# A change to a kernel

A Trainium2 kernel in raw Bass. Each change is traced through the code before it is run; then its result is given, and at the end why.

## The inputs

From the reference program:

~~~python
kernel_name = 'mk_sandwich_d2_jaxref_r8_8ca83f'
~~~

The reference program's inputs, by name, type and shape:

~~~text
L0_attn_hidden_states: float32 [16, 512, 128]
L0_attn_Wq: float32 [128, 128]
L0_attn_Wk: float32 [128, 128]
L0_attn_Wv: float32 [128, 128]
L0_attn_Wb: float32 [4, 128]
L0_attn_conv_q: float32 [128, 4]
L0_attn_conv_k: float32 [128, 4]
L0_attn_conv_v: float32 [128, 4]
L0_attn_fir_s: float32 [4, 32, 3]
L0_attn_fir_m: float32 [4, 32, 15]
L0_attn_fir_l: float32 [4, 32, 63]
L0_attn_gate_w: float32 [4, 5, 128]
L0_attn_gate_b: float32 [4, 5]
L0_attn_log_temp: float32 [4, 1]
L0_attn_eps_param: float32 [4, 1]
L0_attn_norm_w: float32 [32]
L0_attn_Wo: float32 [128, 128]
L0_ffn_g1: float32 [128]
L0_ffn_be1: float32 [128]
L0_ffn_mix_w: float32 [128, 128]
L0_ffn_mix_b: float32 [128]
L0_ffn_g2: float32 [128]
L0_ffn_be2: float32 [128]
L0_ffn_router_w: float32 [128, 8]
L0_ffn_w1: float32 [8, 128, 512]
L0_ffn_b1: float32 [8, 512]
L0_ffn_w2: float32 [8, 512, 128]
L0_ffn_b2: float32 [8, 128]
L1_attn_gamma: float32 [128]
L1_attn_wq: float32 [128, 128]
L1_attn_wk: float32 [128, 128]
L1_attn_wv: float32 [128, 128]
L1_attn_wa: float32 [128, 128]
L1_attn_wg: float32 [128, 128]
L1_attn_wo: float32 [128, 128]
L1_ffn_W1: float32 [128, 512]
L1_ffn_b1: float32 [512]
L1_ffn_quantum_phases: float32 [512]
L1_ffn_quantum_weights_real: float32 [512]
L1_ffn_quantum_weights_imag: float32 [512]
L1_ffn_W2: float32 [512, 128]
L1_ffn_b2: float32 [128]
~~~

## The kernel

This version passes the check below. Parts that the changes do not touch are left out, as marked.

~~~python
import concourse.bass as bass
from concourse import mybir
from contextlib import ExitStack
FP32 = mybir.dt.float32
ALU = mybir.AluOpType
ACT = mybir.ActivationFunctionType
AX = mybir.AxisListType
BATCH, SEQ, D = 16, 512, 128
P = 128
TPS = SEQ // P
NT = BATCH * TPS
H, DH = 4, 32
# ... lines 13 to 15 left out
TAPS = 4
# ... lines 17 to 19 left out
NGATE = 5
NE, FF = 8, 512
FC = FF // P
PADW = 2 * WIN + WIN - 1
class Chain:
    def __init__(self, eng, sem, turn=0, per_turn=0, start=0, waits=None):
        self.sem_of_waits = waits
        self.eng, self.sem, self.base, self.per_turn, self.n = eng, sem, turn * per_turn, per_turn, start
    def __call__(self, ins):
        self.n += 1
        ins.then_inc(self.sem, 1)
        self.eng.wait_ge(self.sem, self.base + self.n)
    def apart(self, ins):
        self(ins)
        self.eng.sem_inc(self.sem_of_waits, 1)
    def end(self):
        assert self.n == self.per_turn, (self.n, self.per_turn)
def wait_apart(eng, sem, value, waits):
    eng.wait_ge(sem, value)
    eng.sem_inc(waits, 1)
def tensors(nc, ctx, tag):
    ctx.callback(nc.all_engine_barrier)
    def sb(name, shape, dt=FP32):
        return ctx.enter_context(nc.sbuf_tensor(f"{tag}_{name}", shape, dt))
    def pb(name, shape, dt=FP32):
        return ctx.enter_context(nc.psum_tensor(f"{tag}_{name}", shape, dt))
    def sem(name):
        held = ctx.enter_context(nc.semaphore(f"{tag}_{name}"))
        ctx.callback(nc.gpsimd.sem_clear, held)
        return held
    return sb, pb, sem
def heads(ap):
    return ap.rearrange("p t (h d) -> p (t h) d", h=H)
def flat(ap):
    return ap.rearrange("p t d -> p (t d)")
def nth(i, u, n, of, side=2):
    return i * (side * of) + (side * n + u + 1)
def one(ap):
    return ap.rearrange("p a n -> p (a n)")
def over(ap, n):
    return ap.unsqueeze(2).to_broadcast([ap.shape[0], ap.shape[1], n])
def row_norm(dve, src, dst, mv, rstd):
    for t in range(TPS):
        ins = dve.tensor_scalar(dst[t], src[t], mv[:, t, 0:1], rstd[:, t:t + 1], ALU.subtract, ALU.mult)
    return ins
def tiles_of(ap):
    return [ap[:, t, :] for t in range(TPS)]
def pair_stats(dve, link, srcs, st, mv, ready):
    for u in range(len(srcs)):
        for t, x in enumerate(srcs[u]()):
            ins = dve.bn_stats(st[u][:, t, :], x)
        link.apart(ins)
        for t in range(TPS):
            ins = dve.bn_aggr(mv[u][:, t, :], st[u][:, t, :])
        ins.then_inc(ready, 1)
def row_stats(dve, link, x, st, mv):
    for t in range(TPS):
        ins = dve.bn_stats(st[:, t, :], x[:, t, :])
        if t == TPS - 1:
            link.apart(ins)
    for t in range(TPS):
        last = dve.bn_aggr(mv[:, t, :], st[:, t, :])
    return last
def delta_inputs(nc, x, w, scr, res):
    with ExitStack() as ctx:
        sb, pb, sem = tensors(nc, ctx, "di")
        two = lambda name, shape: [sb(f"{name}{u}", shape) for u in range(2)]
        wq, wk, wv = (sb(n, [D, D]) for n in ("wq", "wk", "wv"))
        wg = sb("wg", [D, H * NGATE + H])
        taps = sb("taps", [D, 3, TAPS])
        gate_b = sb("gate_b", [P, H * NGATE])
        log_temp = sb("log_temp", [P, H])
        mhalf = sb("mhalf", [P, H * TPS])
        lower = sb("lower", [P, CH])
        upper = sb("upper", [P, CH])
        zrow = sb("zrow", [P, D])
        st, mv, rstd = two("st", [P, TPS, 6]), two("mv", [P, TPS, 2]), two("rstd", [P, TPS])
        xn, xnT = two("xn", [P, TPS, D]), two("xnT", [D, SEQ])
        conv = [two(f"conv{n}", [D, SEQ]) for n in range(3)]
        kact, vact = two("kact", [D, SEQ]), two("vact", [D, SEQ])
# ... lines 100 to 106 stand in the diff
        am, at = two("am", [P, H, TPS, CH]), two("at", [P, H, TPS, CH])
        TAP = (1, 0, 2)
        A = [pb(f"A{u}", [P, 4, 512]) for u in range(2)]
        loaded, consts, x_first, x_rest, x_in, stored, zst, lt, own = (
            sem(n) for n in ("loaded", "consts", "x_first", "x_rest", "x_in", "stored", "zst", "lt", "own"))
# ... lines 112 to 121 stand in the diff
        PAIRS = BATCH // 2
        STORES = 7 * 2
        CONSTS = 6 + 2 * CPT + 1 + H
        SS = 128
        per_head = lambda ap: ap.rearrange("p (g d) -> p g d", d=DH)
        @block.sync
        def _(sp):
            sp.dma_start(X[:, 0:2 * TPS, :], x[0:2, :, :].rearrange("b (t p) d -> p (b t) d", p=P)).then_inc(x_first, 16)
            sp.dma_start(X[:, 2 * TPS:, :], x[2:, :, :].rearrange("b (t p) d -> p (b t) d", p=P)).then_inc(x_rest, 16)
            sp.wait_ge(consts, 1)
            sp.dma_start(scr["xs"].rearrange("(p a) d -> p a d", p=P), zrow[:, :].unsqueeze(1).to_broadcast([P, NTL + DEEP, D])).then_inc(zst, 16)
            for b in range(BATCH):
                sp.dma_start(scr["v"][b, 0:WIN, :], zrow[0:WIN, :]).then_inc(zst, 16)
            sp.wait_ge(x_first, 16)
            sp.sem_inc(x_in, 1)
            sp.wait_ge(x_rest, 16)
            sp.sem_inc(x_in, PAIRS - 1)
            with sp.Fori(0, PAIRS) as i:
                rows = lambda name, u: scr[name][bass.ds(2 * i + u, 1), :, :].rearrange("a p n -> (a p) n")
                for u in range(2):
                    sp.wait_ge(v_ready, nth(i, u, 0, 1))
                    sp.dma_start(scr["v"][bass.ds(2 * i + u, 1), WIN:WIN + SEQ, :].rearrange("a (t p) d -> p (a t) d", p=P), vt[u][:, :, :]).then_inc(stored, 16)
                for name, src, ready, n, of in (("vb", vb, vb_ready, 0, 1), ("k", kt, tok_ready, 0, 1), ("kb", kb, kb_ready, 0, 1)):
                    for u in range(2):
                        sp.wait_ge(ready, nth(i, u, n, of))
                        sp.dma_start(rows(name, u), flat(src[u][:, :, :])).then_inc(stored, 16)
                for u in range(2):
                    sp.wait_ge(act_ready, nth(i, u, 1, 3))
                    sp.dma_start(rows("qT", u), kq[u][:, 1, :]).then_inc(stored, 16)
                for u in range(2):
                    for name, src, ready in (("attnT", at, at_ready), ("A", am, am_ready)):
                        sp.wait_ge(ready, nth(i, u, 0, 1) + (2 if ready is at_ready else 0))
                        sp.dma_start(rows(name, u), src[u][:, :, :, :].rearrange("p h t c -> p (h t c)")).then_inc(stored, 16)
            sp.wait_ge(stored, 16 * STORES * (PAIRS + 1))
            sp.wait_ge(zst, 16 * (BATCH + 1))
        @block.gpsimd
        def _(pool):
            const = Chain(pool, consts)
            for dst, value in ((zrow, 0.0), (ident, 0.0), (lower, -1.0), (upper, 1.0), (mhalf, -0.5)):
                const(pool.memset(dst[:, :], value))
            const(pool.affine_select(out=ident[:, :], in_=ident[:, :], compare_op=ALU.not_equal, fill=1.0,
                                     base=0, pattern=[[-1, P]], channel_multiplier=1))
            for c in range(CPT):
                rows = slice(CH * c, CH * c + CH)
                const(pool.affine_select(out=lower[rows, :], in_=lower[rows, :], compare_op=ALU.is_gt, fill=0.0,
                                         base=0, pattern=[[-1, CH]], channel_multiplier=1))
                const(pool.affine_select(out=upper[rows, :], in_=upper[rows, :], compare_op=ALU.is_ge, fill=0.0,
                                         base=0, pattern=[[1, CH]], channel_multiplier=-1))
            const(pool.memset(head_of[:, :], 0.0))
            for h in range(H):
                const(pool.memset(head_of[h * DH:(h + 1) * DH, h:h + 1], 1.0))
            def norm_powers(i):
                for u in range(2):
                    wait_apart(pool, sums_ready, nth(i, u, 0, 1), pool_waits)
                    pool.tensor_scalar(rstd[u][:, :], mv[u][:, :, 1], 1e-5, None, ALU.add).then_inc(eps_added, 1)
# ... lines 177 to 185 stand in the diff
                for u in range(2):
                    pool.wait_ge(v_ready, nth(i, u, 0, 1))
                    pool.tensor_tensor(heads(vb[u][:, :, :]), heads(vt[u][:, :, :]), over(beta[u][:, :], DH), ALU.mult).then_inc(vb_ready, 1)
                for u in range(2):
                    pool.wait_ge(tok_ready, nth(i, u, 0, 1))
                    pool.tensor_tensor(heads(kb[u][:, :, :]), heads(kt[u][:, :, :]), over(beta[u][:, :], DH), ALU.mult).then_inc(kb_ready, 1)
                for u in range(2):
                    pool.wait_ge(ss_ready, nth(i, u, 1, 2))
                    pool.tensor_tensor(res["rq"][:, bass.ds((2 * i + u) * TPS, TPS), :], ss[u][:, 1, :].rearrange("p (t h) -> p t h", h=H),
                                       mhalf[:, :].rearrange("p (t h) -> p t h", h=H), ALU.pow).then_inc(rq_ready, 1)
                for u in range(2):
                    pool.wait_ge(masked, nth(i, u, 0, 1))
                    bt = beta[u][:, :].rearrange("p (t h) -> p h t", t=TPS).unsqueeze(3).to_broadcast([P, H, TPS, CH])
                    pool.tensor_tensor(am[u][:, :, :, :], am[u][:, :, :, :], bt, ALU.mult).then_inc(am_ready, 1)
            norm_powers(0)
            with pool.Fori(0, PAIRS - 1) as i:
                pair(i, True)
# ... lines 203 to 209 stand in the diff
                pair_stats(dve, link, [lambda: rows(i, 0), lambda: rows(i, 1)], st, mv, sums_ready)
                link.end()
            def norm(i):
                for u in range(2):
                    dve.wait_ge(rstd_ready, nth(i, u, 0, 1))
                    row_norm(dve, rows(i, u), tiles_of(xn[u]), mv[u], rstd[u]).then_inc(xn_ready, 1)
            def pair(i, more):
                link = Chain(dve, own, i, K, waits=dve_waits)
                for n in range(3):
                    for j in range(TAPS - 1):
                        s = TAPS - 1 - j
                        for u in range(2):
                            if j == 0:
                                dve.wait_ge(tap_done, nth(i, u, n, 3))
                            ins = dve.scalar_tensor_tensor(conv[n][u][:, s:], A[u][:, 1 + n, 0:SEQ - s], taps[:, TAP[n], j:j + 1],
                                                           conv[n][u][:, s:], ALU.mult, ALU.add)
                            if j == TAPS - 2:
# ... lines 227 to 232 stand in the diff
                            dve.tensor_tensor(res["logits"][:, bass.ds((2 * i + u) * TPS, TPS), :],
                                              A[u][:, 0, 0:96].rearrange("p (t g) -> p t g", t=TPS)[:, :, 0:20],
                                              gate_b[:, :].unsqueeze(1).to_broadcast([P, TPS, 20]), ALU.add).then_inc(logits_ready, 1)
# ... lines 236 to 248 stand in the diff
                    dve.wait_ge(gram_done, nth(i, u, 0, 1))
                    for dst, n, mask, ready in ((am, 0, lower, masked), (at, 1, upper, at_ready)):
                        m = mask[:, :].unsqueeze(1).unsqueeze(1).to_broadcast([P, H, TPS, CH])
                        src = A[u][:, :, 0:2 * TPS * CH].rearrange("p h (t n c) -> p h t n c", t=TPS, n=2)[:, :, :, n, :]
                        dve.tensor_tensor(dst[u][:, :, :, :], src, m, ALU.mult).then_inc(ready, 1)
                link.end()
            dve.wait_ge(loaded, 16 * 8)
            dve.wait_ge(consts, CONSTS)
            dve.wait_ge(x_in, 1)
            dve.sem_inc(at_ready, 2)
            sums(0)
            norm(0)
            with dve.Fori(0, PAIRS - 1) as i:
                pair(i, True)
            pair(PAIRS - 1, False)
        @block.scalar
        def _(act_e):
            for dst, src in ((wq, "wqT"), (wk, "wkT"), (wv, "wvT"), (wg, "gatesT")):
                act_e.dma_start(dst[:, :], w[src]).then_inc(loaded, 16)
            act_e.dma_start(taps[:, :, :], w["taps"]).then_inc(loaded, 16)
            act_e.dma_start(gate_b[:, :], w["gate_b"].partition_broadcast(P)).then_inc(loaded, 16)
            act_e.dma_start(log_temp[:, :], w["log_temp"].partition_broadcast(P)).then_inc(loaded, 16)
            act_e.dma_start(res["eps"][:, :], w["eps"].partition_broadcast(P)).then_inc(loaded, 16)
            act_e.sem_inc(stored, 16 * STORES)
            act_e.wait_ge(loaded, 16 * 8)
            act_e.activation(res["inv_temp"][:, :], log_temp[:, :], ACT.Exp, scale=-1.0).then_inc(lt, 1)
            def rows_by_channel(i):
                for u in range(2):
                    act_e.wait_ge(xT_done, nth(i, u, 0, 1))
                    act_e.activation(xnT[u][:, :], A[u][:, 0, :], ACT.Copy).then_inc(xnT_ready, 1)
            def pair(i, more):
                def started(n):
                    for u in range(2):
                        act_e.wait_ge(proj_done, nth(i, u, n, 3))
                        act_e.activation(conv[n][u][:, :], A[u][:, 1 + n, :], ACT.Copy, scale=taps[:, TAP[n], TAPS - 1:TAPS]).then_inc(tap_done, 1)
                def activated(n, dst):
                    for u in range(2):
                        act_e.wait_ge(conv_ready, nth(i, u, n, 3))
                        act_e.activation(dst[u], conv[n][u][:, :], ACT.Silu).then_inc(act_ready, 1)
                    if n < 2:
                        for u in range(2):
                            act_e.wait_ge(act_ready, nth(i, u, n, 3))
                            act_e.activation(sq[n][u][:, :], dst[u], ACT.Square).then_inc(sq_ready, 1)
                started(0)
                act_e.wait_ge(stored, (i + 1) * (16 * STORES))
                for u in range(2):
                    act_e.wait_ge(gates_done, nth(i, u, 0, 1))
                    act_e.activation(beta[u][:, :].rearrange("p (t h) -> p t h", t=TPS), A[u][:, 0, 0:96].rearrange("p (t g) -> p t g", t=TPS)[:, :, 20:24],
                                     ACT.Sigmoid).then_inc(beta_ready, 1)
                started(1)
# ... lines 299 to 304 stand in the diff
                    act_e.activation(flat(vt[u][:, :, :]), A[u][:, 3, :], ACT.Copy).then_inc(v_ready, 1)
                for u in range(2):
                    act_e.wait_ge(back_done, nth(i, u, 0, 1))
                    act_e.activation(kq[u][:, 0, :], A[u][:, 1, :], ACT.Copy).then_inc(back_ready, 1)
                if more:
                    rows_by_channel(i + 1)
            rows_by_channel(0)
            with act_e.Fori(0, PAIRS - 1) as i:
                pair(i, True)
            pair(PAIRS - 1, False)
        @block.tensor
        def _(pe):
            pe.wait_ge(loaded, 16 * 8)
            pe.wait_ge(consts, CONSTS)
            def rows_by_channel(i):
                for u in range(2):
                    pe.wait_ge(xn_ready, nth(i, u, 0, 1))
                    for t in range(TPS):
                        ins = pe.transpose(A[u][:, 0, t * P:(t + 1) * P], xn[u][:, t, :], ident[:, :])
                    ins.then_inc(xT_done, 1)
            def pair(i, more):
                for n, wt in enumerate((wk, wq, wv)):
                    for u in range(2):
                        if n == 0:
                            pe.wait_ge(xnT_ready, nth(i, u, 0, 1))
                            pe.wait_ge(at_ready, nth(i, u, 0, 1))
                        pe.matmul(A[u][:, 1 + n, :], wt[:, :], xnT[u][:, :], start=True, stop=True).then_inc(proj_done, 1)
                    if n == 0:
                        for u in range(2):
                            for t in range(TPS):
                                ins = pe.matmul(A[u][:, 0, t * 24:(t + 1) * 24], xnT[u][:, t * P:(t + 1) * P], wg[:, :], start=True, stop=True)
                            ins.then_inc(gates_done, 1)
                def rows_of(n, bank, src):
                    for u in range(2):
                        pe.wait_ge(act_ready, nth(i, u, n, 3))
                        for t in range(TPS):
                            ins = pe.transpose(A[u][:, bank, t * P:(t + 1) * P], src[u][:, t * P:(t + 1) * P], ident[:, :])
                        ins.then_inc(tok_done, 1)
                def squares_of(n):
                    for u in range(2):
                        pe.wait_ge(sq_ready, nth(i, u, n, 2))
                        if n == 0:
                            pe.wait_ge(logits_ready, nth(i, u, 0, 1))
                        else:
                            pe.wait_ge(ss_ready, nth(i, u, 0, 2))
                        for t in range(TPS):
                            at_ = SS + (n * TPS + t) * H
                            ins = pe.matmul(A[u][:, 0, at_:at_ + H], sq[n][u][:, t * P:(t + 1) * P], head_of[:, :], start=True, stop=True)
                        ins.then_inc(sums_done, 1)
                rows_of(0, 1, kact)
                squares_of(0)
                squares_of(1)
                rows_of(2, 3, vact)
                for u in range(2):
                    pe.wait_ge(tok_ready, nth(i, u, 0, 1))
                    for t in range(TPS):
                        ins = pe.transpose(A[u][:, 1, t * P:(t + 1) * P], kt[u][:, t, :], ident[:, :])
                    ins.then_inc(back_done, 1)
                if more:
                    rows_by_channel(i + 1)
                for u in range(2):
                    wait_apart(pe, v_ready, nth(i, u, 0, 1), pe_waits)
                    if more:
                        wait_apart(pe, xnT_ready, nth(i + 1, u, 0, 1), pe_waits)
                    wait_apart(pe, back_ready, nth(i, u, 0, 1), pe_waits)
                    for t in range(TPS):
                        for c in range(CPT):
                            cols = slice(t * P + c * CH, t * P + (c + 1) * CH)
                            for h in range(H):
                                rows = slice(DH * h, DH * h + DH)
                                ins = pe.matmul(A[u][CH * c:CH * c + CH, h, t * 2 * CH:(t + 1) * 2 * CH],
                                                kq[u][rows, 0, cols], kq[u][rows, :, cols], start=True, stop=True)
                    ins.then_inc(gram_done, 1)
            rows_by_channel(0)
            with pe.Fori(0, PAIRS - 1) as i:
                pair(i, True)
            pair(PAIRS - 1, False)
def fir_and_inverses(nc, w, scr, res):
    with ExitStack() as ctx:
        sb, pb, sem = tensors(nc, ctx, "fi")
        NG = H * NGATE
        GC = 4
        F3 = len(FIRS)
        vwin = sb("vwin", [P, BATCH, NWIN, D])
        vst = [sb(f"vst{n}", [P, GC, P]) for n in range(2)]
        TB = 4
        toep = [sb(f"toep{n}", [P, GC * F3, WIN]) for n in range(TB)]
        tmp = [sb(f"tmp{n}", [P, 2, F3, WIN]) for n in range(2)]
        pw = sb("pw", [P, WIN, NG])
        pf = sb("pf", [P, H, F3, WIN])
        oc = sb("oc", [P, WIN, D])
        mx, sm = sb("mx", [P, NT * H]), sb("sm", [P, NT * H])
        gain = sb("gain", [P, H])
        GP = 2
        SHARE = BATCH // GP // 2
        first = {"pool": 0, "dve": SHARE}
        am = {e: [sb(f"am_{e}{m}", [P, CH, CH]) for m in range(2)] for e in ("pool", "dve")}
        um = {e: [sb(f"um_{e}{m}", [P, CH, CH]) for m in range(2)] for e in ("pool", "dve")}
        pr = {e: sb(f"pr_{e}", [P, CH * CH // 4 + CH]) for e in ("pool", "dve")}
        F = [pb(f"F{n}", [P, 2, 512]) for n in range(2)]
        win_in, own, pown, toep_in = sem("win_in"), sem("own"), sem("pown"), [sem(f"toep_in{n}") for n in range(TB)]
        down, fir_summed = sem("down"), sem("fir_summed")
        vst_ready, fir_done, fir_read, exps, prb, pw_out, pw_in, oc_out = (
            sem(n) for n in ("vst_ready", "fir_done", "fir_read", "exps", "prb", "pw_out", "pw_in", "oc_out"))
        mats_in = {e: [sem(f"mats_in_{e}{m}") for m in range(2)] for e in ("pool", "dve")}
        mats_out = {e: [sem(f"mats_out_{e}{m}") for m in range(2)] for e in ("pool", "dve")}
        solved = {e: sem(f"solved_{e}") for e in ("pool", "dve")}
        sub, pf_ready = sem("sub"), sem("pf_ready")
        pool_waits, dve_waits, pe_waits = sem("pool_waits"), sem("dve_waits"), sem("pe_waits")
        block = ctx.enter_context(nc.Block())
        L, PR, eps = res["logits"], res["probs"], res["eps"]
        L4 = L[:, :, :].rearrange("p t (h g) -> p (t h) g", h=H)
        P4 = PR[:, :, :].rearrange("p t (h g) -> p (t h) g", h=H)
        def matrices(eng, e, k):
            g = first[e] + k
            if k >= 2:
                eng.wait_ge(solved[e], k - 1)
            for b in range(GP):
                for c in range(CPT):
                    src = scr["A"][g * GP + b, c * CH:(c + 1) * CH, :].rearrange("i (x j) -> x i j", j=CH)
                    p0 = b * 64 + c * 16
                    eng.dma_start(am[e][k % 2][p0:p0 + 16, :, :], src).then_inc(mats_in[e][k % 2], 16)
        @block.sync
        def _(sp):
            matrices(sp, "dve", 0)
            for b in range(BATCH):
                sp.dma_start(vwin[:, b, :, :], bass.AP(tensor=scr["v"].tensor, offset=b * (SEQ + WIN) * D,
                                                       ap=[[D, P], [WIN * D, NWIN], [1, D]])).then_inc(win_in, 16)
            matrices(sp, "dve", 1)
            with sp.Fori(0, D // GC // TB) as i:
                for u in range(TB):
                    sp.wait_ge(fir_done, TB * i + u + 1)
                    rows = w["fir_pad"][bass.ds((TB * i + u) * (GC * F3), GC * F3), :]
                    src = bass.AP(tensor=rows.tensor, offset=rows.offset, ap=[[1, P], [PADW, GC * F3], [1, WIN]])
                    sp.dma_start(toep[u][:, :, :], src).then_inc(toep_in[u], 16)
            matrices(sp, "pool", 2)
            matrices(sp, "dve", 2)
            sp.wait_ge(fir_summed, D // GC)
            sp.dma_start(scr["ofir"].rearrange("b (j t) d -> (b j) t d", t=WIN), oc[:, :, :]).then_inc(oc_out, 16)
            matrices(sp, "pool", 3)
            matrices(sp, "dve", 3)
            sp.wait_ge(oc_out, 16)
        def solve(eng, e, chain, m, turn):
            A_, U, R = am[e][m], um[e][m], pr[e]
            wait_apart(eng, mats_out[e][m], 16 * (turn + 1), pool_waits if e == "pool" else dve_waits)
# ... lines 450 to 471 left out
        def _(dve):
# ... lines 473 to 480 left out
            dve.tensor_tensor(L4, L4, over(mx[:, :], NGATE), ALU.subtract).then_inc(sub, 1)
# ... lines 482 to 485 left out
            link(dve.reciprocal(sm[:, :], sm[:, :]))
            smh = sm[:, :].rearrange("p (t h) -> p t h", h=H)
            link(dve.tensor_tensor(smh, smh, gain[:, :].unsqueeze(1).to_broadcast([P, NT, H]), ALU.mult))
            link(dve.tensor_tensor(P4, P4, over(sm[:, :], NGATE), ALU.mult))
# ... lines 490 to 496 left out
            def solve_group(k):
                chain = Chain(dve, down, k, SOLVE, waits=dve_waits)
# ... lines 499 to 510 left out
            with dve.Fori(0, H) as h:
                with dve.Fori(0, DH // GC // 2) as k:
                    for u in range(2):
                        grp = h * (DH // GC) + k * 2 + u
# ... lines 515 to 565 left out
def delta_rule(nc, scr, res):
    with ExitStack() as ctx:
        sb, pb, sem = tensors(nc, ctx, "dr")
# ... lines 569 to 577 left out
        S = sb("S", [D, GB, D])
        diag = sb("diag", [D, D])
        PAIRS, PB = 2, GB // 2
# ... lines 581 to 583 left out
        consts, w_done, w_ready, state_zero, pe_waits = (sem(n) for n in ("consts", "w_done", "w_ready", "state_zero", "pe_waits"))
# ... lines 585 to 587 left out
        stored = [sem("stored0"), sem("stored1")]
# ... lines 589 to 607 left out
        def _(pool):
            const = Chain(pool, consts)
            const(pool.memset(diag[:, :], 0.0))
            for h in range(H):
                r = slice(h * DH, (h + 1) * DH)
                const(pool.memset(diag[r, r], 1.0))
        @block.tensor
        def _(pe):
            pe.sem_inc(o_done, TPS + 1)
            pe.sem_inc(w_done, 1)
            def w_part(g, m, b, c):
                if c == 0:
                    wait_apart(pe, w_ready, GB * g + b + 1, pe_waits)
                wait_apart(pe, w_done, CPT * (GB * g + b) + c + 1, pe_waits)
                r = slice(c * CH, (c + 1) * CH)
                for t in range(TPS):
                    for h in range(H):
                        hd = slice(h * DH, (h + 1) * DH)
                        ins = pe.matmul(UW[b % 2][hd, t, r], kb[m][b][r, t, hd], tT[m][b][r, h * TPS + t, :], start=True, stop=True)
                ins.then_inc(w_done, 1)
            def u_chunk(m, n):
                t, c = n // CPT, n % CPT
                r = slice(c * CH, (c + 1) * CH)
                for b in range(GB):
                    for h in range(H):
                        at_ = (b % PB) * D + h * DH
                        pe.matmul(W[b // PB][r, at_:at_ + DH], tT[m][b][r, h * TPS + t, :], vb[m][b][r, t, h * DH:(h + 1) * DH],
                                  start=(b % PB == 0 and h == 0), stop=False, skip_group_check=True)
            def chunk(g, m, n):
# ... lines 637 to 650 left out
                for k in range(PAIRS):
                    wait_apart(pe, ua_ready, g * NS + n * PAIRS + k + 1, pe_waits)
                    for b in range(PB * k, PB * (k + 1)):
                        for h in range(H):
                            hd = slice(h * DH, (h + 1) * DH)
                            ins = pe.matmul(SP_[k][hd, (b % PB) * DH:(b % PB + 1) * DH], kk[m][b][r, t, hd], us[r, b, t, hd],
                                            start=(n == 0 and b % PB == 0), stop=False, skip_group_check=True)
                    ins.then_inc(s_done, 1)
                for b in range(GB):
                    for h in range(H):
                        hd = slice(h * DH, (h + 1) * DH)
# ... lines 662 to 666 left out
            with pe.Fori(0, TURNS // 2) as j:
                for b in range(GB):
                    for c in range(CPT):
                        if b == c == 0:
                            wait_apart(pe, loads[0], LOADS * (j + 1), pe_waits)
                        w_part(2 * j, 0, b, c)
                for m in range(2):
# ... lines 674 to 677 left out
                    for n in range(CPS):
                        chunk(g, m, n)
                        if m == 0:
                            if n == 0:
                                wait_apart(pe, loads[1], LOADS * (j + 1), pe_waits)
                            w_part(g + 1, 1, n // CPT, n % CPT)
        @block.vector
        def _(dve):
            dve.wait_ge(consts, 1 + H)
            with dve.Fori(0, TURNS // 2) as j:
                for m in range(2):
                    g = 2 * j + m
                    dve.memset(S[:, :, :], 0.0).then_inc(state_zero, 1)
                    for n in range(CPS):
                        t, c = n // CPT, n % CPT
                        r = slice(c * CH, (c + 1) * CH)
                        two = lambda ap: ap.rearrange("p (b d) -> p b d", b=PB)
                        for k in range(PAIRS):
                            dve.wait_ge(ws_done, g * NS + n * PAIRS + k + 1)
                            dve.tensor_copy(us[r, PB * k:PB * (k + 1), t, :], two(W[k][r, 0:PB * D])).then_inc(ua_ready, 1)
                        for k in range(PAIRS):
                            dve.wait_ge(s_done, g * NS + n * PAIRS + k + 1)
                            state = SP_[k][:, 0:PB * DH].rearrange("p (b d) -> p b d", b=PB).unsqueeze(2).to_broadcast([D, PB, H, DH])
                            mask = diag[:, :].rearrange("p (h d) -> p h d", h=H).unsqueeze(1).to_broadcast([D, PB, H, DH])
# ... lines 702 to 704 left out
        def _(act_e):
            act_e.sem_inc(w_ready, 2)
            act_e.sem_inc(o_ready, 2)
            for m in range(2):
                act_e.sem_inc(stored[m], 16 * GB)
# ... lines 710 to 712 left out
            with act_e.Fori(0, TURNS // 2) as j:
                for b in range(GB):
                    w_out(2 * j, 0, b)
                for m in range(2):
                    g = 2 * j + m
                    for t in range(TPS):
                        act_e.wait_ge(stored[t % 2], (TPS // 2 * g + t // 2 + 1) * (16 * GB))
# ... lines 720 to 722 left out
                        for b in range(GB):
                            act_e.dma_start(scr["o"][bass.ds(g * GB + b, 1), :, t * D:(t + 1) * D].rearrange("a p n -> (a p) n"), oo[t % 2][:, b, :]).then_inc(stored[t % 2], 16)
                        if m == 0:
                            w_out(g + 1, 1, t)
            for m in range(2):
                act_e.wait_ge(stored[m], 16 * GB * (TPS // 2 * TURNS + 1))
def attention_output(nc, w, scr, res):
    U = 4
    with ExitStack() as ctx:
        sb, pb, sem = tensors(nc, ctx, "ao")
# ... lines 733 to 736 left out
        mhalf = sb("mhalf", [P, TPS * H])
        of, dl, vt = ([each(f"{n}{m}", [P, TPS, D]) for m in range(2)] for n in ("of", "dl", "vt"))
        o, t1, sq, h0, h1, c1 = (each(n, [P, TPS, D]) for n in ("o", "t1", "sq", "h0", "h1", "c1"))
        ss, rs = each("ss", [P, TPS * H]), each("rs", [P, TPS * H])
# ... lines 741 to 744 left out
        consts, loaded, wo_ready, mix_ready, stored, own, pown = (sem(n) for n in ("consts", "loaded", "wo_ready", "mix_ready", "stored", "own", "pown"))
        paths_in = [sem("paths_in0"), sem("paths_in1")]
        paths_used, gated, sum_ready, sq_ready, sums_ready, eps_added, r_ready, rows_ready, tp_done, xT_ready, pr_done, rp_done, x2_ready, x_added, bias_added = (
            sem(n) for n in ("paths_used", "gated", "sum_ready", "sq_ready", "sums_ready", "eps_added", "r_ready", "rows_ready", "tp_done", "xT_ready",
                             "pr_done", "rp_done", "x2_ready", "x_added", "bias_added"))
        pool_waits, dve_waits = sem("pool_waits"), sem("dve_waits")
# ... lines 751 to 756 left out
        def gate(b, k):
            g = PR[:, bass.ds(b * TPS, TPS), :].rearrange("p t (h g) -> p (t h) g", h=H)[:, :, k:k + 1]
            return g.to_broadcast([P, TPS * H, DH])
# ... lines 760 to 773 left out
        def _(pool):
            pool.memset(mhalf[:, :], -0.5).then_inc(consts, 1)
            pool.wait_ge(consts, 1)
            with pool.Fori(0, GROUPS // 2) as j:
                for m in range(2):
                    i = 2 * j + m
                    pool.wait_ge(paths_in[m], PATHS * (j + 1))
                    for u in range(U):
                        pool.wait_ge(sum_ready, nth(i, u, 0, 1, U))
                        pool.tensor_tensor(heads(t1[u][:, :, :]), heads(dl[m][u][:, :, :]), gate(U * i + u, 3), ALU.mult).then_inc(pown, 1)
                        pool.wait_ge(pown, nth(i, u, 0, 1, U))
                        pool.tensor_tensor(t1[u][:, :, :], t1[u][:, :, :], of[m][u][:, :, :], ALU.add).then_inc(gated, 1)
                    for n in range(NORMS):
                        for u in range(U):
                            src, dst, k, scale, eps = (ss[u][:, :], rs[u][:, :], TPS * H, 1.0 / DH, 1e-5) if n == 0 else (mv[u][:, :, 1], rstd[u][:, :], TPS, 1.0, 1e-5)
# ... lines 789 to 794 left out
                            pool.tensor_tensor(dst, dst, mhalf[:, 0:k], ALU.pow).then_inc(r_ready, 1)
        @block.vector
        def _(dve):
# ... lines 798 to 802 left out
            dve.sem_inc(stored, 16 * U)
            K = 5 + 3 * U + 2
            with dve.Fori(0, GROUPS // 2) as j:
                for m in range(2):
                    i = 2 * j + m
                    link = Chain(dve, own, i, K, waits=dve_waits)
# ... lines 809 to 816 left out
                    for u in range(U):
                        ins = dve.tensor_tensor(heads(o[u][:, :, :]), heads(vt[m][u][:, :, :]), gate(U * i + u, 4), ALU.mult)
# ... lines 819 to 822 left out
                    for u in range(U):
                        dve.wait_ge(sq_ready, nth(i, u, 0, 1, U))
                        dve.reduce_sum(ss[u][:, :], heads(sq[u][:, :, :]), axis=AX.X).then_inc(sums_ready, 1)
                    for u in range(U):
                        dve.wait_ge(r_ready, nth(i, u, 0, NORMS, U))
                        dve.tensor_tensor(heads(o[u][:, :, :]), heads(o[u][:, :, :]), over(rs[u][:, :], DH), ALU.mult).then_inc(rows_ready, 1)
# ... lines 829 to 839 left out
                    dve.wait_ge(stored, 16 * U * (i + 1))
# ... lines 841 to 866 left out
        def _(act_e):
            act_e.wait_ge(loaded, CONST)
            with act_e.Fori(0, GROUPS) as i:
                for u in range(U):
                    act_e.wait_ge(sum_ready, nth(i, u, 0, 1, U) + U)
                    act_e.activation(flat(sq[u][:, :, :]), flat(o[u][:, :, :]), ACT.Square).then_inc(sq_ready, 1)
# ... lines 873 to 880 left out
                for u in range(U):
                    act_e.dma_start(scr["c1"][bass.ds(U * i + u, 1), :, :].rearrange("a p n -> (a p) n"), flat(c1[u][:, :, :])).then_inc(stored, 16)
            act_e.wait_ge(stored, 16 * U * (GROUPS + 1))
# ... lines 884 to 908 left out
def route(nc, w, scr, res):
    with ExitStack() as ctx:
        sb, pb, sem = tensors(nc, ctx, "rt")
# ... lines 912 to 917 left out
        ones, before = sb("ones", [P, P]), sb("before", [P, P])
# ... lines 919 to 962 left out
        def _(dve):
            dve.wait_ge(consts, 4)
            link = Chain(dve, own)
            ov = lambda a: over(a[:, :], NE)
# ... lines 967 to 972 left out
            link(dve.reciprocal(sm[:, :], sm[:, :]))
            link(dve.tensor_tensor(E[:, :, :], E[:, :, :], ov(sm), ALU.mult))
            def first_of(vals, best, mask):
                link(dve.reduce_max(best, vals[:, :, :], axis=AX.X))
                link(dve.tensor_tensor(mask[:, :, :], vals[:, :, :], over(best, NE), ALU.is_lt))
# ... lines 978 to 1017 left out
        sb, pb, sem = tensors(nc, ctx, "ex")
# ... lines 1019 to 1141 left out
def gate_loop(nc, w, scr, res):
    with ExitStack() as ctx:
        sb, pb, sem = tensors(nc, ctx, "gl")
        two = lambda name, shape, dt=FP32: [sb(f"{name}{u}", shape, dt) for u in range(2)]
# ... lines 1146 to 1148 left out
        mhalf = sb("mhalf", [P, TPS])
        st, mv, rstd = two("st", [P, TPS, 6]), two("mv", [P, TPS, 2]), two("rstd", [P, TPS])
        f, h, o = (two(n, [P, TPS, D]) for n in ("f", "h", "o"))
        xT, k, a, sg, y = (two(n, [D, SEQ]) for n in ("xT", "k", "a", "sg", "y"))
        yk = [two(f"yk{m}", [P, TOPK, TPS, D]) for m in range(2)]
        sl = [two(f"sl{m}", [P, TOPK, TPS], I32) for m in range(2)]
# ... lines 1155 to 1158 left out
        pool_waits, dve_waits = sem("pool_waits"), sem("dve_waits")
# ... lines 1160 to 1172 left out
        def _(pool):
            pool.memset(mhalf[:, :], -0.5).then_inc(consts, 1)
# ... lines 1175 to 1185 left out
            def powers(i, n):
                for u in range(2):
# ... lines 1188 to 1190 left out
                    pool.tensor_tensor(rstd[u][:, :], rstd[u][:, :], mhalf[:, :], ALU.pow).then_inc(r_ready, 1)
            def pair(i, m, more):
                powers(i, 0)
                if more:
# ... lines 1195 to 1197 left out
                if more:
# ... lines 1199 to 1209 left out
        def _(dve):
# ... lines 1211 to 1213 left out
            K = 15
            with dve.Fori(0, PAIRS // 2) as j:
                for m in range(2):
                    i = 2 * j + m
                    link = Chain(dve, own, i, K, waits=dve_waits)
# ... lines 1219 to 1274 left out
            dve.wait_ge(own, K * PAIRS)
# ... lines 1276 to 1307 left out
def phase_ffn(nc, w, res, out):
# ... lines 1309 to 1314 left out
    with ExitStack() as ctx:
        sb, pb, sem = tensors(nc, ctx, "pf")
# ... lines 1317 to 1320 left out
        mhalf = sb("mhalf", [P, TPS])
# ... lines 1322 to 1326 left out
        bank = [[pb(f"bank{m}{u}", [P, SEQ]) for u in range(U)] for m in range(2)]
# ... lines 1328 to 1332 left out
        pool_waits, dve_waits = sem("pool_waits"), sem("dve_waits")
# ... lines 1334 to 1347 left out
        def _(pool):
            pool.memset(mhalf[:, :], -0.5).then_inc(consts, 1)
            pool.wait_ge(consts, 1)
            pool.sem_inc(x_ready, U)
            def powers(i, n):
                for u in range(U):
# ... lines 1354 to 1356 left out
                    pool.tensor_tensor(rstd[u][:, :], rstd[u][:, :], mhalf[:, :], ALU.pow).then_inc(r_ready, 1)
# ... lines 1358 to 1369 left out
        def _(dve):
# ... lines 1371 to 1392 left out
            K = 3 * U + FC
            with dve.Fori(0, GROUPS) as i:
                link = Chain(dve, own, i, K, waits=dve_waits)
# ... lines 1396 to 1466 left out
def build(nc, w, out):
    scr = {name: nc.dram_tensor(f"scratch_{name}", shape, FP32, kind="Internal").ap() for name, shape in (
        ("v", (BATCH, WIN + SEQ, D)), ("k", (BATCH, P, SEQ)), ("kb", (BATCH, P, SEQ)), ("vb", (BATCH, P, SEQ)), ("qT", (BATCH, D, SEQ)),
        ("A", (BATCH, P, SEQ)), ("attnT", (BATCH, P, SEQ)), ("T", (BATCH // 2, P, CH * CH)), ("probs", (BATCH * SEQ, H * NGATE)),
# ... lines 1471 to 1520 left out
~~~

## The check

Each version is built for the chip and then run in the instruction-level simulator with its race detector on. The run must end, and the outputs must be finite and agree with the reference within bounds. A version can fail by a data race, a semaphore race, a deadlock, NaN or inf, wrong values, a read of memory that it has not written, or a refusal by the build. The simulator fills memory that was never written with NaN and refuses most reads of bytes that still belong to an earlier tile.

## Change 1, to the kernel above

~~~diff
--- before.py
+++ after.py
@@ -100,7 +100,7 @@
         sq = [two(f"sq{n}", [D, SEQ]) for n in range(2)]
         head_of = sb("head_of", [D, H])
         ss = two("ss", [P, 2, TPS * H])
-        rn = two("rn", [P, TPS * H])
+        root, rn = two("root", [P, TPS * H]), two("rn", [P, TPS * H])
         kt, kb, vt, vb = (two(n, [P, TPS, D]) for n in ("kt", "kb", "vt", "vb"))
         kq = two("kq", [D, 2, SEQ])
         beta = two("beta", [P, TPS * H])
@@ -112,10 +112,10 @@
         ln_own, rq_ready = sem("ln_own"), sem("rq_ready")
         sums_ready, eps_added, rstd_ready, xn_ready, xT_done, xnT_ready, proj_done, gates_done = (
             sem(n) for n in ("sums_ready", "eps_added", "rstd_ready", "xn_ready", "xT_done", "xnT_ready", "proj_done", "gates_done"))
-        tap_done, conv_ready, act_ready, tok_done, sq_ready, ss_ready, ss_eps, rn_ready = (
-            sem(n) for n in ("tap_done", "conv_ready", "act_ready", "tok_done", "sq_ready", "ss_ready", "ss_eps", "rn_ready"))
-        v_ready, vb_ready, kb_ready, tok_ready, back_done, back_ready, beta_ready, gram_done, masked, at_ready, am_ready, sums_done, logits_ready = (
-            sem(n) for n in ("v_ready", "vb_ready", "kb_ready", "tok_ready", "back_done", "back_ready", "beta_ready", "gram_done", "masked", "at_ready", "am_ready", "sums_done", "logits_ready"))
+        tap_done, conv_ready, act_ready, tok_done, sq_ready, ss_ready = (
+            sem(n) for n in ("tap_done", "conv_ready", "act_ready", "tok_done", "sq_ready", "ss_ready"))
+        v_ready, vb_ready, kb_ready, tok_ready, back_done, back_ready, beta_ready, gram_done, masked, root_ready, at_ready, am_ready, sums_done, logits_ready = (
+            sem(n) for n in ("v_ready", "vb_ready", "kb_ready", "tok_ready", "back_done", "back_ready", "beta_ready", "gram_done", "masked", "root_ready", "at_ready", "am_ready", "sums_done", "logits_ready"))
         pool_waits, dve_waits, pe_waits = sem("pool_waits"), sem("dve_waits"), sem("pe_waits")
         block = ctx.enter_context(nc.Block())
         X, ident = res["x"], res["ident"]
@@ -177,9 +177,6 @@
                     pool.wait_ge(eps_added, nth(i, u, 0, 1))
                     pool.tensor_tensor(rstd[u][:, :], rstd[u][:, :], mhalf[:, 0:TPS], ALU.pow).then_inc(rstd_ready, 1)
             def pair(i, more):
-                for u in range(2):
-                    pool.wait_ge(ss_ready, nth(i, u, 0, 2))
-                    pool.tensor_tensor(rn[u][:, :], ss[u][:, 0, :], mhalf[:, :], ALU.pow).then_inc(rn_ready, 1)
                 if more:
                     norm_powers(i + 1)
                 pool.wait_ge(stored, (i + 1) * (16 * STORES))
@@ -203,7 +200,7 @@
             pair(PAIRS - 1, False)
         @block.vector
         def _(dve):
-            K = 3 * (TAPS - 2)
+            K = 3 * (TAPS - 2) + 1
             rows = lambda i, u: [one(X[:, bass.ds((2 * i + u) * TPS + t, 1), :]) for t in range(TPS)]
             def sums(i):
                 link = Chain(dve, ln_own, i, 2, waits=dve_waits)
@@ -227,6 +224,17 @@
                                 ins.then_inc(conv_ready, 1)
                         if j < TAPS - 2:
                             link(ins)
+                    if n == 1 and more:
+                        wait_apart(dve, x_in, i + 2, dve_waits)
+                        sums(i + 1)
+                    if n == 2:
+                        for u in range(2):
+                            dve.wait_ge(root_ready, nth(i, u, 0, 1))
+                            ins = dve.reciprocal(rn[u][:, :], root[u][:, :])
+                        link(ins)
+                        dve.wait_ge(stored, (i + 1) * (16 * STORES))
+                        for u in range(2):
+                            dve.tensor_tensor(heads(kt[u][:, :, :]), per_head(A[u][:, 1, :]), over(rn[u][:, :], DH), ALU.mult).then_inc(tok_ready, 1)
                     for u in range(2):
                         if n == 0:
                             dve.wait_ge(beta_ready, nth(i, u, 0, 1))
@@ -236,13 +244,6 @@
                         else:
                             dve.wait_ge(sums_done, nth(i, u, n - 1, 2))
                             dve.tensor_scalar(ss[u][:, n - 1, :], A[u][:, 0, SS + (n - 1) * TPS * H:SS + n * TPS * H], 1e-6, None, ALU.add).then_inc(ss_ready, 1)
-                if more:
-                    wait_apart(dve, x_in, i + 2, dve_waits)
-                    sums(i + 1)
-                dve.wait_ge(stored, (i + 1) * (16 * STORES))
-                for u in range(2):
-                    dve.wait_ge(rn_ready, nth(i, u, 0, 1))
-                    dve.tensor_tensor(heads(kt[u][:, :, :]), per_head(A[u][:, 1, :]), over(rn[u][:, :], DH), ALU.mult).then_inc(tok_ready, 1)
                 if more:
                     norm(i + 1)
                 for u in range(2):
@@ -299,6 +300,9 @@
                 activated(0, [kact[u][:, :] for u in range(2)])
                 started(2)
                 activated(1, [kq[u][:, 1, :] for u in range(2)])
+                for u in range(2):
+                    act_e.wait_ge(ss_ready, nth(i, u, 0, 2))
+                    act_e.activation(root[u][:, :], ss[u][:, 0, :], ACT.Sqrt).then_inc(root_ready, 1)
                 activated(2, [vact[u][:, :] for u in range(2)])
                 for u in range(2):
                     act_e.wait_ge(tok_done, nth(i, u, 1, 2))
~~~

### Trace

1. The hunks, in order.
- Line 100: adds `root`, two tiles [P, TPS*H], 64 bytes per partition each.
- Line 112: drops semaphores `ss_eps` and `rn_ready`, adds `root_ready`.
- Line 177: Pool loses the `rn` pow, its wait on `ss_ready` and its increment of `rn_ready`.
- Line 203: `K` becomes `3 * (TAPS - 2) + 1`.
- Line 227: on Vector, `sums(i + 1)` moves to n == 1. At n == 2, before the `ss` step, come the `root_ready` waits, two reciprocals into `rn`, a `link`, the `stored` wait and the `kt` multiply (reads bank 1, increments `tok_ready`).
- Line 236: the old place of `sums`, the `stored` wait and `kt` is removed.
- Line 299: Scalar gains a Sqrt of `ss[u][:, 0, :]` into `root[u]`, after `activated(1)`.

2. Names and space. `rn_ready` and `ss_eps` have no use left in this function. `root` costs 128 bytes per partition, and the semaphore total falls by one. Sqrt is a ScalarE function and reciprocal a VectorE one; all operands are SBUF fp32 [128, 16]. `head_of` sums of squares plus 1e-6 are positive, so 1/sqrt equals the old power -0.5 to within small error. The Trainium skill's page on ScalarE activation tables describes the back end placing table loads. Legal.

3. Chain count. `link(ins)` under `if j < TAPS - 2` stands after the u loop, so j = 0, 1 give two links for each n, six in all. The reciprocal adds one at n == 2: 7 = 3*2 + 1. `link.end()` holds, both in the loop and in `pair(PAIRS - 1, False)`. `sums` uses `ln_own` with its own 2 per turn, so interleaving does not disturb `own`.

4. Does the chain `ss` → `root` → `rn` → `kt` have all its waits? At n == 1 Vector waits `sums_done` >= 4i+u+1 and writes `ss[u][:, 0, :]`, `ss_ready` 4i+u+1. Scalar waits `nth(i, u, 0, 2)` = 4i+u+1 and increments `root_ready` to 2i+u+1; Vector waits 2i+u+1. i = 0: 1, 2; i = 3: 7, 8; i = 7: 15, 16. The second reciprocal carries the `own` increment, and Vector's queue is strict FIFO, so the wait covers both before `rn` is read. The skill's VectorE page warns that a same-engine read after write needs such a wait, and `link(ins)` supplies it.

5. Overwrites along that chain. `root` for i+1 is written after `ss_ready` of i+1, which follows the reciprocals of i. `ss[u][:, 0, :]` for i+1 is written by Vector after it waited `root_ready` of i. `ss[u][:, 1, :]` for i+1 against Pool's read for i: `am_ready` → store → `stored` → `beta_ready` → Vector orders it. These close.

6. Can the new waits form a cycle? Vector at n == 2 needs the Sqrt, which follows `started(2)` and `activated(1)`. Those need `proj_done` for n == 2 and `conv_ready` for n == 1, already given. The first `sums_done` needs `act_ready` and `sq_ready` of n = 0 and `logits_ready`, given at n = 0. The `stored` wait is for stores of pair i-1, none of which needs what stands behind that wait on Vector. `squares_of(1)` needs `ss_ready` of n = 0, given before Vector reaches n == 2. No cycle.

7. Moved `sums(i + 1)`. It rewrites `st` and `mv` after `norm(i)` in program order, and `norm(i)` waited `rstd_ready` of i, so Pool's read of `mv` is over. `x_in` is waited at i+2, at most 8, and SP raises it to 1 + 7 = 8. Pool rewrites `rstd` only after `sums_ready` of i+1, behind `norm(i)`. Closed.

8. Moved `kt`. Its read of bank 1 follows `sums_done` of n = 0, an increment by a later matmul than `rows_of(0, 1, kact)`; matmuls complete in program order. Its write follows `stored` and the earlier pair's `gram_done`. Closed for `kt` itself.

9. What did `tok_ready` promise besides `kt`? In the version before, both `ss` steps stood ahead of `kt` on Vector, so `tok_ready` also meant that `A[u][:, 0, ...]` had been read for n = 2. Now the order at n == 2 is `kt` for u = 0 and 1, then `dve.wait_ge(sums_done, nth(i, u, n - 1, 2))` and `dve.tensor_scalar(ss[u][:, n - 1, :], A[u][:, 0, SS + (n - 1) * TPS * H:SS + n * TPS * H], ...)`. With SS = 128 and TPS*H = 16 that reads bank 0, columns 144 to 159, after `tok_ready` is given. Who next writes bank 0, and after which wait?

10. Pairs 0 to 6, `more` true. `rows_by_channel(i + 1)` waits `xn_ready` of i+1, given by `norm(i + 1)`, which follows the `ss` step on Vector. The gram matmuls of u also wait `xnT_ready` of i+1, behind that transpose. For i = 0 this is `xn_ready` >= 3, 4; for i = 3, 9, 10. Ordered.

11. Pair 7, `more` false. There is no `rows_by_channel` and no `xnT_ready` wait. After `squares_of(1)` TensorE runs `rows_of(2, 3, vact)` (waits `act_ready`), the `kt` transposes (wait `tok_ready` >= 15, 16), then gram with `wait_apart(pe, v_ready, ...)` and `wait_apart(pe, back_ready, ...)`. `v_ready` comes from Scalar behind `tok_done`; `back_ready` from Scalar behind `back_done`. `act_ready` for n = 2 rests on `conv_ready`, earlier on Vector than `kt`. None of them rests on a Vector instruction later than `kt`.

12. Do the bytes meet? The `at` tile [P, H, TPS, CH] stored into 512 columns gives CH = 32. Gram with h = 0 writes `A[u][CH * c:CH * c + CH, 0, t * 64:(t + 1) * 64]`; t = 2 writes columns 128 to 191, which contain 144 to 159, on all four quadrants. So the last pair's `ss[u][:, 1, :]` read and the gram write touch the same bytes with no order between them. The increment of `ss_ready` from that read, 4*7 + 3 + u, is waited only by Pool for `rq`, and TensorE waits nothing of Pool afterwards. `gram_done` is awaited by Vector later, which orders nothing the other way: the write itself may start before the read.

13. Would timing hide it? Between `tok_ready` and gram stand transposes and a Scalar copy, so the read probably ends first and values may be right. That is a matter of time, not of order. The skill's PSUM page also calls for a guard by bank and quadrant between TensorE writes and VectorE reads, and here none exists. A race detector that follows semaphores sees the unordered pair.

14. Weighing. Counts, space, operands and the new semaphore hold, and no cycle exists. The one fault is certain in structure: in `pair(PAIRS - 1, False)` the second `ss` read of bank 0 is no longer covered by `tok_ready`, and the `xnT_ready` wait that covers it elsewhere is under `if more`. The forecast is a data race on PSUM bank 0 of `A[u]` in the last pair.

Verdict before the run: it fails with a data race (chance of passing: 6 in 100).

### Result

The version failed with a data race.

~~~text
PsumBankConflict: PSUM bank conflict (core 0): PE WRITE(di_A0) and the earlier DVE READ(di_A0) both use PSUM bank 0, partitions 0-31, and nothing orders them: the earlier instruction is DVE instruction #443 and engine PE is only synchronized with DVE instructions through #442.
Prior Instruction I-606 : DVE TensorScalarPtr wait:S[di_sums_done]>=31 out=[dt.float32@di_ss0_set+16:[[32, 128], [1, 16]]] in=[dt.float32@di_A0_set+144:[[2048, 128], [1, 16]], 0.000001] op0=AluOpType.add reverse0=False op1=AluOpType.bypass reverse1=False apply_transpose=False is_tensor_scalar_addr=False is_scalar_tensor_tensor=False is_tensor_tensor_scan=False negate_second_output=False  update:S[di_ss_ready]++1
Current Instruction I-1134 :  PE Matmult out=[dt.float32@di_A0_set:[[2048, 32], [1, 64]]] in=[dt.float32@di_kq0_set:[[1024, 32], [512, 2], [1, 32]], dt.float32@di_kq0_set:[[1024, 32], [1, 32]]] start_tensor_calc=True stop_tensor_calc=True tile_size=(32, 32) tile_position=(0, 0) 
~~~

## Trying a fix

Step 11 found this fault and step 12 its bytes: DVE #443 is the last pair's second `ss` read for u = 0 (`sums_done` >= 31, columns 144 to 159), past the #442 that PE knows. The gram loop must wait for that read's own `ss_ready`, which leaves the early `kt` in place.

~~~diff
--- before.py
+++ after.py
@@ -369,4 +369,5 @@
                 for u in range(2):
                     wait_apart(pe, v_ready, nth(i, u, 0, 1), pe_waits)
+                    wait_apart(pe, ss_ready, nth(i, u, 1, 2), pe_waits)
                     if more:
                         wait_apart(pe, xnT_ready, nth(i + 1, u, 0, 1), pe_waits)
~~~

In pair 7 the new waits ask for `ss_ready` >= 31 and 32, the increments of exactly the two reads of bank 0. Those need only `sums_done` of `squares_of(1)`, which TensorE issues earlier, and waits that never need this pair's gram, so no cycle forms. All `ss_ready` increments come from Vector in order, so later ones are safe. `pe_waits` is only counted up in the printed lines. A second hidden fault is the remaining risk. Chance of passing: 90 in 100.

The patched version passed the check.

The pass confirms that `ss_ready` orders the gram matmuls behind the bank 0 reads, with no further fault shown; the patched version was not run on a chip. The patch cures the fault and keeps the early `kt` and the Sqrt route. It gives up only the last pair's freedom to start gram before that read; in pairs 0 to 6 the wait repeats an order that `xnT_ready` already gave.

## Why change 1 failed

A TensorE write and a VectorE read in one PSUM bank and quadrant must be ordered even where their bytes differ, by the message and the Trainium skill's PSUM page. Before the change both `ss` reads preceded `kt` on Vector, so `tok_ready` covered them. A chip is exposed too, though the intervening transposes and Scalar copy make an actual meeting unlikely (not run).

The trace in hindsight. Steps 9 to 12 decided it, and they hold.

Step 12 argued from the byte overlap at t = 2, while the checker stopped earlier, at t = 0, on the bank rule that step 13 cites. CH = 32 was derived from the shape of the `at` store; the printed 64-column, 32-partition output confirms it. The failing run settles that the last pair's read was unordered. The pass of the patched version, under this checker, agrees with steps 3 to 8 finding no second fault.

To carry over. When an instruction that increments a semaphore is moved ahead of another read or write on the same engine, list what its waiters had relied on it to cover, and check the peeled last turn, where waits under `if more` vanish. Compare the PSUM accesses of two engines by bank and quadrant, not only by bytes.
